# A change to a kernel

A Trainium2 kernel in raw Bass. Each change is traced through the code before it is run; then its result is given, and at the end why.

## The inputs

From the reference program:

~~~python
kernel_name = 'mk_gnn_preln_d1_gnn_r8_e9d974'
_drawn_inputs = setup_inputs
def setup_inputs(seed: int=0):
    np.random.seed(seed)
    _w = jnp.asarray
    def _rec_inputs():
        import jax
        import jax.numpy as jnp
        _gk = jax.random.key(seed)
        x = -0.0002928 + 1 * jax.random.normal(jax.random.fold_in(_gk, 1), (1250, 512), jnp.float32)
        _s = jax.random.randint(jax.random.fold_in(_gk, 2), (20000,), 0, 1250, jnp.int32)
        _d = jax.random.randint(jax.random.fold_in(_gk, 3), (20000,), 0, 1250, jnp.int32)
        _loop = jnp.arange(1250, dtype=jnp.int32)
        src = jnp.concatenate([_s, _d, _loop])
        dst = jnp.concatenate([_d, _s, _loop])
        _o = jnp.argsort(dst, stable=True)
        src = src[_o]
        dst = dst[_o]
        return (x, src, dst)
    x, src, dst = _rec_inputs()
    def _L0_gnn_setup():
        import jax, jax.numpy as jnp
        import numpy as np
        N, IN_DIM, OUT_DIM, H = (1024, 512, 512, 4)
        E = 16384
        HC = H * OUT_DIM
        key = jax.random.key(seed)
        ks = jax.random.split(key, 12)
        s = 1.0 / np.sqrt(IN_DIM)
        return {'x': jax.random.normal(ks[0], (N, IN_DIM), dtype=jnp.float32), 'edge_index': jax.random.randint(ks[1], (2, E), 0, N, dtype=jnp.int64), 'Wq': jax.random.normal(ks[2], (IN_DIM, HC), dtype=jnp.float32) * s, 'bq': jnp.zeros((HC,), dtype=jnp.float32), 'Wk': jax.random.normal(ks[3], (IN_DIM, HC), dtype=jnp.float32) * s, 'bk': jnp.zeros((HC,), dtype=jnp.float32), 'Wv': jax.random.normal(ks[4], (IN_DIM, HC), dtype=jnp.float32) * s, 'bv': jnp.zeros((HC,), dtype=jnp.float32), 'Wskip': jax.random.normal(ks[5], (IN_DIM, HC), dtype=jnp.float32) * s, 'bskip': jnp.zeros((HC,), dtype=jnp.float32), 'Wlin': jax.random.normal(ks[6], (HC, OUT_DIM), dtype=jnp.float32) / np.sqrt(HC), 'blin': jnp.zeros((OUT_DIM,), dtype=jnp.float32), 'gamma': jnp.ones((OUT_DIM,), dtype=jnp.float32), 'beta': jnp.zeros((OUT_DIM,), dtype=jnp.float32)}
    _L0_gnn_all = _L0_gnn_setup()
    _L0_gnn_in = {k: v for k, v in _L0_gnn_all.items() if k in ('Wq', 'bq', 'Wk', 'bk', 'Wv', 'bv', 'Wskip', 'bskip', 'Wlin', 'blin', 'gamma', 'beta')}
    del _L0_gnn_all
    return {'x': x, 'src': src, 'dst': dst, 'L0_gnn_Wq': _L0_gnn_in['Wq'], 'L0_gnn_bq': _L0_gnn_in['bq'], 'L0_gnn_Wk': _L0_gnn_in['Wk'], 'L0_gnn_bk': _L0_gnn_in['bk'], 'L0_gnn_Wv': _L0_gnn_in['Wv'], 'L0_gnn_bv': _L0_gnn_in['bv'], 'L0_gnn_Wskip': _L0_gnn_in['Wskip'], 'L0_gnn_bskip': _L0_gnn_in['bskip'], 'L0_gnn_Wlin': _L0_gnn_in['Wlin'], 'L0_gnn_blin': _L0_gnn_in['blin'], 'L0_gnn_gamma': _L0_gnn_in['gamma'], 'L0_gnn_beta': _L0_gnn_in['beta']}
def setup_inputs(seed=0):
    import zlib
    import numpy as np
    out = dict(_drawn_inputs(seed))
    spreads = {'L0_gnn_bq': (0.0, 0.8),
     'L0_gnn_bk': (0.0, 0.8),
     'L0_gnn_bv': (0.0, 0.1),
     'L0_gnn_bskip': (0.0, 0.1),
     'L0_gnn_blin': (0.0, 0.1),
     'L0_gnn_gamma': (1.0, 0.2),
     'L0_gnn_beta': (0.0, 0.1)}
    factors = {}
    for name, (base, spread) in spreads.items():
        noise = np.random.default_rng([zlib.crc32(name.encode()), seed]).standard_normal(out[name].shape)
        drawn = base * np.exp(spread * noise) if base else spread * noise
        out[name] = jnp.asarray(drawn.astype(out[name].dtype))
    for name, factor in factors.items():
        out[name] = (out[name] * factor).astype(out[name].dtype)
    return out
~~~

## The kernel

This version passes the check below. Parts that the changes do not touch are left out, as marked.

~~~python
from contextlib import ExitStack
import concourse.bass as bass
from concourse import mybir
F32 = mybir.dt.float32
F32R = mybir.dt.float32r
F16 = mybir.dt.float16
I16 = mybir.dt.int16
I32 = mybir.dt.int32
ALU = mybir.AluOpType
ACT = mybir.ActivationFunctionType
AX_X = mybir.AxisListType.X
RMAX = bass.bass_isa.ReduceOp.max
P = 128
N = 1250
D = 512
H = 4
KT = D // P
NT = (N + P - 1) // P
NP = NT * P
LAST = N - (NT - 1) * P
E = 41250
EP = 125
CH = E // EP
J = 10
PARTS = 2
JP = J // PARTS
TB = 3
CB = CH // TB
DIV_SHIFT = 14
DIV = (1 << DIV_SHIFT) // J + 1
assert all((n * DIV) >> DIV_SHIFT == n // J for n in range(CH + J)) and (CH + J) * DIV < 1 << 24
SLOTS = 2
WIN_SLOTS = SLOTS + 2
WIN = 32
NW = NP // WIN
SB = (N + 3) // 4
SBP = SB + SB % 2
SCALE = float(D) ** -0.5
BIG = 1e30
COUNT_SCALE = 4.0
NONE = 2.0 ** -60
NONE_SCALE = 2e28
EPS = 1e-5
CH_N = [(0, 512), (512, 1024), (1024, N)]
X_PARTS = [(0, NT // 2), (NT // 2, NT - 1)]
TG = [(0, 4), (4, 8), (8, NT)]
def rows_of(s):
    return P if s < NT - 1 else LAST
def three(nc, out, l_hi, l_lo, r_hi, r_lo, start, stop):
    nc.tensor.matmul(out, l_hi, r_hi, start=start, stop=False, skip_group_check=True)
    nc.tensor.matmul(out, l_hi, r_lo, start=False, stop=False, skip_group_check=True)
    return nc.tensor.matmul(out, l_lo, r_hi, start=False, stop=stop, skip_group_check=True)
QM, KM, VM, LM, SM = range(5)
NAMES = ("Wq", "Wk", "Wv", "Wl", "Ws")
PAIR = {QM: 0, KM: 1, VM: 2, LM: 3, SM: 2}
WORK = ([("M", 0)], [("M", 1), ("M", 2)], [("M", 3)], [("uw", 0)], [("A", 0)], [("A", 1), ("A", 2)],
        [("A", 3), ("turn", 0)], [("vs", 0)], [("B", 0), ("B", 1)], [("B", 2), ("B", 3)])
RAW = {KM: (1, 3, 0), QM: (1, 3, 1), LM: (1, 3, 2), VM: (0, 2, 0), SM: (0, 2, 1)}
SPLIT = {1: ((VM, 0),), 2: ((LM, 0),), 4: ((KM, 1),), 7: ((SM, 0),), 8: ((QM, 1),)}
FETCH = {0: ((VM, 0), (LM, 0)), 2: ((SM, 0),), 3: ((KM, 1),), 6: ((QM, 1),)}
IN_BANKS = [(kind, m) for work in WORK for kind, m in work if kind != "B"]
WH = NW // H
TILE_WINS = P // WIN
UNROLL = 2
MOST_GROUPS = NW * (CH // J)
def fold_and_count(nc, io, keep, dram, sem):
    with ExitStack() as ctx:
        sb = lambda name, shape, dt: ctx.enter_context(nc.sbuf_tensor(name, shape, dt))
        raw = [sb(f"raw{j}", [P, KT, D], F32) for j in range(2)]
        w_hi = [keep["m_hi"]] + [sb(f"w_hi{m}", [P, KT, D], F32R) for m in range(1, 4)]
        w_lo = [keep["m_lo"]] + [sb(f"w_lo{m}", [P, KT, D], F32R) for m in range(1, 4)]
        o_hi, o_lo = keep["a_hi"], keep["a_lo"]
        xs = sb("xs", [P, NT, D], F32)
        zero = sb("zero_r", [P, D], F32R)
        ones = sb("ones", [P, P], F32)
        zero16 = sb("zero16", [EP, SB], F16)
# ... lines 77 to 105 left out
        with ExitStack() as early:
            tmp = lambda name, dt: early.enter_context(nc.sbuf_tensor(name, [EP, CH], dt))
            src_i, dst_i, dw_i = (tmp(name, I32) for name in ("src_i", "dst_i", "dw_i"))
            srcf, dstf, dwf, blk = (tmp(name, F32) for name in ("srcf", "dstf", "dwf", "blk"))
        hot_key = sb("hot_key", [EP, SLOTS, J, P], F16)
        hot_col = sb("hot_col", [EP, SLOTS, J, SBP], F16)
        flat = xs[:, :, :].rearrange("p t d -> p (t d)")
        logs = [flat[:, s * 4 * SB:(s + 1) * 4 * SB] for s in range(2)]
        uw_rows = flat[0:4, 8 * SB:8 * SB + D]
        vs_rows = flat[0:4, 8 * SB + D:8 * SB + 2 * D]
        prod = [ctx.enter_context(nc.psum_tensor(f"prod{j}", [P, D], F32)) for j in range(2)]
        bps = [ctx.enter_context(nc.psum_tensor(f"bps{m}", [P, D], F32)) for m in range(KT)]
        wbank = [ctx.enter_context(nc.psum_tensor(f"wbank{k}", [P, D], F32)) for k in range(2)]
        win = [b[:, 0:SB] for b in wbank]
        dots = wbank[0][:, 448:448 + H]
        hps = [b[:, :].rearrange("p (c n) -> p c n", c=KT) for b in prod + bps[:2]]
        gps = [bps[b][0:CB, 0:EP] for b in range(TB)]
        edges_in, bias_in, row_in = sem("edges_in"), sem("bias_in"), sem("row_in")
        x_in = [sem(f"x_in{k}") for k in range(len(X_PARTS) + 1)]
# ... lines 125 to 128 left out
                                                         sem("vals_done"), sem("rng_done"))
        vs_turn, vs_cleared, dve_turn = sem("vs_turn"), sem("vs_cleared"), sem("dve_turn")
        stats_done, var_done, std_done, norm_done = sem("stats_done"), sem("var_done"), sem("std_done"), sem("norm_done")
        h_done, ht_done, ht_hi, ht_lo = sem("h_done"), sem("ht_done"), sem("ht_hi_done"), sem("ht_lo_done")
        w_hi_done = [sem(f"w_hi_done{m}") for m in range(5)]
        w_lo_done = [sem(f"w_lo_done{m}") for m in range(5)]
        eye_added = sem("eye_added")
        bias_ready, dots_done = sem("bias_ready"), sem("dots_done")
# ... lines 137 to 145 left out
        logs_done, masked = sem("logs_done"), sem("masked")
# ... lines 147 to 149 left out
        def schedule():
            for hh in range(UNROLL):
                for i in range(WH):
                    yield hh * WH + i, hh, i
        TILES = UNROLL * WH // TILE_WINS
        SLOT_USES = (TILES + 1) // 2, TILES // 2
        MASK_AT = {min(TILE_WINS * (tile + 1) + 1, UNROLL * WH - 1): tile for tile in range(TILES)}
        def slot_uses(rd, tile):
            return SLOT_USES[tile % 2] * rd + tile // 2
        def raw_uses(h, m):
            return RAW[m][1] * h + RAW[m][2]
        def of_head(rd, hh, following):
            h = UNROLL * rd + hh + following
            return h, (h % H if following and hh == UNROLL - 1 else h)
        def quarters(h, kind, m):
            return 8 * h + (0 if kind == "M" else 4) + m
        def in_bank(hh, kind, m):
            n = len(IN_BANKS) * hh + IN_BANKS.index((kind, m))
            return prod[n % 2], n
        PER_ROUND = UNROLL * len(IN_BANKS)
        def done_before(h, kind=None, m=0):
            return len(IN_BANKS) * (h + 1) + (IN_BANKS.index((kind, m)) + 1 if kind else 0)
# ... lines 172 to 215 left out
            def iota(out, pattern, base=0, step=0):
                nc.gpsimd.iota(out, pattern=pattern, base=base, channel_multiplier=step,
                               allow_small_or_imprecise_dtypes=True).then_inc(consts, 1)
# ... lines 219 to 230 left out
            def split_lo(h, m):
                pool.wait_ge(w_hi_done[m], h + 1)
                nc.gpsimd.tensor_tensor(w_lo[PAIR[m]][:, :, :], raw[RAW[m][0]][:, :, :],
                                        w_hi[PAIR[m]][:, :, :].bitcast(F32), ALU.subtract).then_inc(w_lo_done[m], 1)
                pool.wait_ge(w_lo_done[m], h + 1)
                pool.sem_inc(raw_free[RAW[m][0]], 1)
# ... lines 237 to 247 left out
        def _(act):
            def split_hi(h, m):
                act.wait_ge(raw_in[RAW[m][0]], 16 * raw_uses(h, m) + 16)
                if m in (QM, KM):
                    act.wait_ge(prod_done, done_before(h - 1, "uw"))
                elif m == SM:
                    act.wait_ge(prod_done, done_before(h, "A", KT - 1))
                else:
                    act.wait_ge(b_part, h + 1)
                if m == LM:
                    act.wait_ge(eye_added, h + 1)
                nc.scalar.copy(w_hi[PAIR[m]][:, :, :], raw[RAW[m][0]][:, :, :]).then_inc(w_hi_done[m], 1)
            def store(taken, lows, m, to):
                act.wait_ge(prod_hi, taken)
                act.wait_ge(prod_lo, lows)
                act.dma_start(to(0)[:, m, :], o_hi[:, m, :].bitcast(F32)).then_inc(stored[m], 16)
                act.dma_start(to(1)[:, m, :], o_lo[:, m, :].bitcast(F32)).then_inc(stored[m], 16)
            def take_product(rd, hh, kind, m):
                bank, n = in_bank(hh, kind, m)
                act.wait_ge(prod_done, done_before(UNROLL * rd) + n + 1)
                act.wait_ge(stored[m], 32 * (2 * (UNROLL * rd + hh) + (kind == "A")) + 32)
                nc.scalar.copy(o_hi[:, m, :], bank[:, :]).then_inc(prod_hi, 1)
            act.sem_inc(logs_done, 2)
            for m in range(KT):
# ... lines 272 to 274 left out
            nc.scalar.activation(std[:, :], std[:, :], ACT.Sqrt).then_inc(std_done, 1)
            act.wait_ge(norm_done, 1)
            for t in range(NT):
                nc.scalar.activation(xs[:, t, :], xs[:, t, :], ACT.Relu, bias=nmr[:, t:t + 1],
                                     scale=rstd[:, t:t + 1]).then_inc(h_done, 1)
                if t >= 1:
                    act.wait_ge(ht_done, t)
                    nc.scalar.copy(keep["hT_hi"][:, :, (t - 1) * P:t * P], hps[(t - 1) % len(hps)]).then_inc(ht_hi, 1)
            act.wait_ge(ht_done, NT)
            nc.scalar.copy(keep["hT_hi"][:, :, (NT - 1) * P:NP], hps[(NT - 1) % len(hps)]).then_inc(ht_hi, 1)
            split_hi(0, QM)
            act.wait_ge(tiny_done, 1)
            act.wait_ge(bias_ready, 1)
            with act.Fori(0, H // UNROLL) as rd:
                pending = []
                act.wait_ge(prod_done, done_before(UNROLL * rd))
                act.sem_inc(act_turn, 1)
                nc.scalar.copy(bias_now[:, :, :, :], bias_r[:, bass.ds(UNROLL * KT * rd, UNROLL * KT)]).then_inc(now_ready, 1)
                for wi, hh, i in schedule():
                    h = UNROLL * rd + hh
# ... lines 295 to 313 left out
                        if kind in "MA":
                            take_product(rd, hh, kind, m)
            act.wait_ge(b_done, 1)
            for m in range(KT):
                act.wait_ge(stored[m], 16 * 4 * H + 32)
                nc.scalar.copy(o_hi[:, m, :], bps[m][:, :]).then_inc(prod_hi, 1)
            act.wait_ge(rows_done, 1)
            nc.scalar.copy(keep["v_row"][:, :], prod[0][:, :])
        @block.vector
        def _(dve):
# ... lines 324 to 326 left out
            def sums_of_x(tiles):
                for _ in range(tiles):
                    t = rows_left.pop(0)
                    if t in arrivals:
                        dve.wait_ge(x_in[arrivals[t]], 16)
                    nc.vector.bn_stats(stats[:, t, :], xs[:, t, :]).then_inc(stats_done, 1)
            def step(ins, tiles=0):
                count[0] += 1
                ins.then_inc(step_d, 1)
                sums_of_x(tiles)
                dve.wait_ge(step_d, count[0])
            dve.sem_inc(ht_lo, len(hps))
            dve.sem_inc(prod_lo, 2)
            dve.wait_ge(edges_in, 32)
            step(nc.vector.tensor_scalar(dw_i[:, :], dst_i[:, :], 5, None, ALU.arith_shift_right))
# ... lines 342 to 353 left out
                nc.vector.tensor_reduce(ends[:, b, 0:1], gps[b], AX_X, ALU.min)
                last = nc.vector.tensor_reduce(ends[:, b, 1:2], gps[b], AX_X, ALU.max)
            step(last, 1)
            dve.wait_ge(consts, 12)
            for b in range(TB):
                last = nc.vector.tensor_scalar(flag0[:, b, :], win_i[:, :], ends[:, b, 0:1], None, ALU.is_ge)
            step(last, 1)
# ... lines 361 to 395 left out
            step(last)
            nc.vector.tensor_scalar(std[:, :], mv[:, :, 1], EPS, None, ALU.add).then_inc(var_done, 1)
            dve.wait_ge(std_done, 1)
            step(nc.vector.reciprocal(rstd[:, :], std[:, :]))
            nc.vector.scalar_tensor_tensor(out=nmr[:, :], in0=mv[:, :, 0], scalar=-1.0, in1=rstd[:, :],
                                           op0=ALU.mult, op1=ALU.mult).then_inc(norm_done, 1)
            dve.wait_ge(rng_done, 1)
            step(nc.vector.tensor_scalar(first_chunk[:, :], rng[0:1, 0, :], -1.0, float(CH), ALU.mult, ALU.add))
# ... lines 404 to 409 left out
            nc.vector.tensor_tensor(win_range[:, 1, :], to_last[:, :], first_chunk[:, :], ALU.add)
            nc.vector.tensor_copy(win_range[:, 0, :], first_chunk[:, :]).then_inc(ranges_ready, 1)
            dve.wait_ge(dots_done, 1)
            nc.vector.tensor_copy(keep["bqbk"][:, :], dots)
            dve.wait_ge(ranges_ready, 1)
            turns = [dve.alloc_register(f"dve_turn{k}") for k in range(SLOTS)]
            for turn in turns:
                dve.reg_mov(turn, 1)
            def keys_of(w, slot):
                nc.vector.tensor_scalar(win_iota[:, slot, :], iota_key[:, :], win_key[:, bass.ds(w, 1)], None, ALU.add
                                        ).then_inc(win_keys, 1)
            keys_of(0, 0)
            for t in range(NT):
                dve.wait_ge(ht_hi, t + 1)
                nc.vector.tensor_tensor(keep["hT_lo"][:, :, t * P:(t + 1) * P], hps[t % len(hps)],
                                        keep["hT_hi"][:, :, t * P:(t + 1) * P].bitcast(F32),
                                        ALU.subtract).then_inc(ht_lo, 1)
            nc.vector.memset(vs_rows, 0.0).then_inc(vs_cleared, 1)
            with dve.Fori(0, H // UNROLL) as rd:
                pending = []
# ... lines 430 to 436 left out
                            last = nc.vector.scalar_tensor_tensor(out=d, in0=keep["ident"][:, :],
                                                                  scalar=first[:, bass.ds(h, 1)], in1=d,
                                                                  op0=ALU.mult, op1=ALU.add)
# ... lines 440 to 503 left out
        def _(pe):
            def product(out, a, b, m, start, stop):
                a, b = PAIR[a], PAIR[b]
                for c in range(KT):
                    last = three(nc, out, w_hi[a][:, c, m * P:(m + 1) * P], w_lo[a][:, c, m * P:(m + 1) * P],
                                 w_hi[b][:, c, :], w_lo[b][:, c, :], start and c == 0, stop and c == KT - 1)
                return last
            def bias_rows(out, hh, group, matrix, start, stop):
                for c in range(KT):
                    for half, w in enumerate((w_hi, w_lo)):
                        last = nc.tensor.matmul(out[0:4, :], bias_now[:, hh * KT + c, group, :], w[PAIR[matrix]][:, c, :],
                                                start=start and c == 0 and half == 0,
                                                stop=stop and c == KT - 1 and half == 1, skip_group_check=True)
                return last
# ... lines 518 to 554 left out
                last = nc.tensor.transpose(gps[b], dwf[:, b * CB:(b + 1) * CB], keep["ident"][0:EP, 0:EP])
            last.then_inc(gt_done, 1)
            pe.wait_ge(bias_ready, 1)
            nc.tensor.matmul(dots, ones[:, :], bkq4[:, :], start=True, stop=True).then_inc(dots_done, 1)
            for t in range(NT):
                pe.wait_ge(h_done, t + 1)
                pe.wait_ge(ht_lo, t + 1)
                for c in range(KT):
                    last = nc.tensor.transpose(hps[t % len(hps)][:, c, :], xs[:, t, c * P:(c + 1) * P], keep["ident"][:, :])
                last.then_inc(ht_done, 1)
            pe.wait_ge(ht_lo, NT + len(hps))
            pe.wait_ge(ranges_ready, 1)
            for m in range(KT):
                nc.tensor.matmul(bps[m][:, :], zero[:, 0:P], zero[:, :], start=True, stop=False, skip_group_check=True)
# ... lines 569 to 598 left out
            nc.tensor.matmul(prod[0][:, :], pick_v[:, :], vs_rows, start=True, stop=True)
            nc.tensor.matmul(prod[1][:, :], pick_s[:, :], vs_rows, start=True, stop=True).then_inc(rows_done, 1)
def attend(nc, io, keep, dram, sem):
    with ExitStack() as ctx:
        sb = lambda name, shape, dt: ctx.enter_context(nc.sbuf_tensor(name, shape, dt))
        m_r = [keep["m_hi"], keep["m_lo"]]
        a_r = [keep["a_hi"], keep["a_lo"]]
        g_r = [sb(f"g_{x}", [P, NT, D], F32R) for x in ("hi", "lo")]
        qt_r = [sb(f"qt_{x}", [P, KT, P], F32R) for x in ("hi", "lo")]
        pt_r = [sb(f"pt_{x}", [P, NT, P], F32R) for x in ("hi", "lo")]
        q = sb("q", [P, KT, NP], F32)
        y = sb("y", [P, NT, D], F32)
        probs = sb("probs", [P, N], F32)
        logs = sb("logs_in", [P, N], F32)
        w_r = sb("w_r", [P, KT, 2, H], F32R)
        r = sb("r", [P, H * NT], F32)
        r2 = sb("r2", [P, NT, 2 * H], F32)
        r3 = sb("r3", [P, NT, H], F32)
# ... lines 617 to 624 left out
        rstd = sb("rstd2", [P, NT], F32)
        nmr = sb("nmr2", [P, NT], F32)
        x = q[:, :, :].rearrange("p c n -> p (c n)").rearrange("p (t d) -> p t d", t=NT)
        h_r = (keep["hT_hi"], keep["hT_lo"])
        sps = ctx.enter_context(nc.psum_tensor("sps", [P, 3 * 512], F32))
        tps = [ctx.enter_context(nc.psum_tensor(f"tps{g}", [P, 4, P], F32)) for g in range(len(TG))]
        wps = [ctx.enter_context(nc.psum_tensor(f"wps{b}", [P, 512], F32)) for b in range(2)]
# ... lines 632 to 638 left out
        w_r_done, r_done, r_out, r_turned, r_ready = (sem("w_r_done"), sem("r_done"), sem("r_out"), sem("r_turned"),
                                                      sem("r_ready"))
        chain, mx_done, amax_done, total_done, share_done = (sem("chain"), sem("mx_done"), sem("amax_done"),
                                                           sem("total_done"), sem("share_done"))
        m_ready, q_padded = sem("m_ready"), sem("q_padded")
        u_done, row_turn, r2_cleared = sem("u_done"), sem("row_turn"), sem("r2_cleared")
        st_done, yb_done = sem("st_done"), sem("yb_done")
        var_done, std_done, norm_ready = sem("var_done"), sem("std_done2"), sem("norm_ready")
        z_done, zg_done, xb_done, out_early, out_late, out_stored = (
            sem("z_done"), sem("zg_done"), sem("xb_done"), sem("out_early"), sem("out_late"), sem("out_stored"))
        block = ctx.enter_context(nc.Block())
        W0, W1, START = 11 + NT, 11, NT // 2
        R_ROWS, R_TURN = 3, 7
        EARLY = NT - 3
        BATCHES = [(0, EARLY), (EARLY, NT - 1), (NT - 1, NT)]
        def use(h, i):
            return START + (W0, W1)[i % 2] * h + i // 2
        def use_pv(h, t):
            return START + W0 * h + 11 + t
        @block.sync
        def _(sp):
# ... lines 660 to 667 left out
            for start, end in ((0, NT // 2), (NT // 2, NT - 1)):
                sp.dma_start(x[:, start:end, :], io["x"][start * P:end * P, :].rearrange("(t p) d -> p t d", p=P)
                             ).then_inc(x_in, 16)
            sp.dma_start(x[0:LAST, NT - 1, :], io["x"][(NT - 1) * P:N, :]).then_inc(x_in, 16)
            with sp.Fori(0, EARLY) as t:
                sp.wait_ge(out_early, t + 1)
# ... lines 674 to 703 left out
        def _(pe):
            def scores(c, n):
                a, b = CH_N[c]
                for k in range(KT):
                    last = three(nc, sps[:, a:b], qt_r[0][:, k, :], qt_r[1][:, k, :], h_r[0][:, k, a:b],
                                 h_r[1][:, k, a:b], k == 0, k == KT - 1)
                if c == len(CH_N) - 1:
                    last.then_inc(s_done, 1)
            def transposes(g, n):
                pe.wait_ge(pt_lo, 3 * n + g + 1)
                a, b = TG[g]
                for s in range(a, b):
                    last = nc.tensor.transpose(tps[g][0:rows_of(s), s - a, :], probs[:, s * P:s * P + rows_of(s)],
                                               keep["ident"][:, :])
                last.then_inc(t_done, 1)
            def apply(h, t, n):
                pe.wait_ge(w_free[0], use_pv(h, t) + 1)
                pe.wait_ge(g_lo, NT * h + NT)
                for g, (a, b) in enumerate(TG):
                    pe.wait_ge(pt_lo, 3 * n + g + 4)
                    for s in range(a, b):
                        p = rows_of(s)
                        last = three(nc, wps[0][:, :], pt_r[0][0:p, s, :], pt_r[1][0:p, s, :], g_r[0][0:p, s, :],
                                     g_r[1][0:p, s, :], s == 0, s == NT - 1)
                last.then_inc(w_done[0], 1)
            def rows_times(s, i, before):
                b = i % 2
                pe.wait_ge(w_free[b], before + 1)
                for k in range(KT):
                    last = three(nc, wps[b][:, :], h_r[0][:, k, s * P:(s + 1) * P], h_r[1][:, k, s * P:(s + 1) * P],
                                 a_r[0][:, k, :], a_r[1][:, k, :], k == 0, k == KT - 1)
                last.then_inc(w_done[b], 1)
            pe.sem_inc(s_done, 1)
            pe.sem_inc(m_ready, 1)
            for s in range(NT):
                if s == R_ROWS:
                    pe.wait_ge(w_r_done, 1)
                    for a, b in CH_N:
                        for k in range(KT):
                            for half in range(2):
                                last = nc.tensor.matmul(sps[0:2 * H, a:b], w_r[:, k, :, :].rearrange("p a h -> p (a h)"),
                                                        h_r[half][:, k, a:b], start=(k == 0 and half == 0),
                                                        stop=(k == KT - 1 and half == 1))
                    last.then_inc(r_done, 1)
                if s == R_TURN:
                    pe.wait_ge(r_out, 1)
                    for t in range(NT):
                        last = nc.tensor.transpose(tps[0][0:rows_of(t), 0, t * 2 * H:(t + 1) * 2 * H],
                                                   probs[0:2 * H, t * P:t * P + rows_of(t)], keep["ident"][0:2 * H, 0:2 * H])
                    last.then_inc(r_turned, 1)
                rows_times(s, s, s // 2)
            pe.wait_ge(w_done[1], START)
            pe.sem_inc(a_used, 1)
            pe.wait_ge(r_ready, 1)
            with pe.Fori(0, H) as h:
                pe.wait_ge(m_ready, h + 1)
                for m in range(KT):
# ... lines 761 to 770 left out
                pe.wait_ge(a_in, 32 * h + 32)
                for s in range(NT // 2):
                    rows_times(s, 12 + s, use(h, 12 + s))
                pe.wait_ge(qt_lo, NT * h + 1)
                for c in range(len(CH_N)):
                    scores(c, NT * h)
                for s in range(NT // 2, NT):
# ... lines 778 to 795 left out
        def _(act):
            def q_hi(h, t, n):
                act.wait_ge(s_done, n + 1)
                nc.scalar.copy(qt_r[0][:, :, :], q[:, :, bass.ds(t * P, P)]).then_inc(qt_hi, 1)
            def softmax(n):
                act.wait_ge(shift_done, n + 1)
                nc.scalar.activation(probs[:, :], sps[:, 0:N], ACT.Exp, bias=shift[:, :],
                                     accum_out=den[:, :]).then_inc(exp_done, 1)
            def take_g(h, s):
                i = 12 + s
                act.wait_ge(w_done[i % 2], use(h, i) + 1)
                nc.scalar.copy(g_r[0][:, s, :], wps[i % 2][:, :]).then_inc(g_hi, 1)
            def take_pt(n):
                for g, (a, b) in enumerate(TG):
                    act.wait_ge(t_done, 3 * n + g + 1)
                    whole = [s for s in range(a, b) if rows_of(s) == P]
                    z = a + len(whole)
                    last = nc.scalar.copy(pt_r[0][:, a:z, :], tps[g][:, 0:z - a, :])
                    if z < b:
                        last = nc.scalar.copy(pt_r[0][0:LAST, z, :], tps[g][0:LAST, z - a, :])
                    last.then_inc(pt_hi, 1)
            act.sem_inc(w_free[0], 1)
            act.sem_inc(w_free[1], 1)
            act.wait_ge(q_padded, 1)
            def start_head(h):
                nc.scalar.mul(u[:, :], keep["uw"][:, 0:KT, bass.ds(h, 1)].rearrange("p c a -> p (c a)"), SCALE
                              ).then_inc(u_done, 1)
                act.wait_ge(u_done, h + 1)
                for m in range(KT):
                    for c, (a, b) in enumerate(CH_N):
                        i = 3 * m + c
                        act.wait_ge(w_done[i % 2], use(h, i) + 1)
                        nc.scalar.activation(q[:, m, a:b], wps[i % 2][:, 0:b - a], ACT.Identity,
                                             bias=u[:, m:m + 1], scale=SCALE).then_inc(w_free[i % 2], 1)
                act.wait_ge(w_free[0], use(h, 10) + 2)
                act.wait_ge(w_free[1], use(h, 11) + 2)
                q_hi(h, 0, NT * h)
                for s in range(NT // 2):
                    take_g(h, s)
                q_hi(h, 1, NT * h + 1)
                take_g(h, NT // 2)
                softmax(NT * h)
                for s in range(NT // 2 + 1, NT):
                    take_g(h, s)
            def step(h, t):
                n = NT * h + t
                take_pt(n)
                q_hi(h, t + 2, n + 2)
                softmax(n + 1)
            def batch_std(b):
                start, end = BATCHES[b]
                act.wait_ge(var_done, b + 1)
                nc.scalar.activation(std[:, start:end], std[:, start:end], ACT.Sqrt).then_inc(std_done, 1)
                act.wait_ge(norm_ready, b + 1)
            def z(start, end):
                for t in range(start, end):
                    nc.scalar.activation(y[:, t, :], y[:, t, :], ACT.Identity, bias=nmr[:, t:t + 1],
                                         scale=rstd[:, t:t + 1]).then_inc(z_done, 1)
# ... lines 854 to 876 left out
        def _(dve):
            def q_lo(t, n):
                dve.wait_ge(qt_hi, n + 1)
                nc.vector.tensor_tensor(qt_r[1][:, :, :], q[:, :, bass.ds(t * P, P)], qt_r[0][:, :, :].bitcast(F32),
                                        ALU.subtract).then_inc(qt_lo, 1)
# ... lines 882 to 894 left out
            def split_g(h, s):
                i = 12 + s
                dve.wait_ge(g_hi, NT * h + s + 1)
                nc.vector.tensor_tensor(g_r[1][:, s, :], wps[i % 2][:, :], g_r[0][:, s, :].bitcast(F32),
                                        ALU.subtract).then_inc(w_free[i % 2], 1)
                if s == NT - 1:
                    dve.wait_ge(w_free[1], use(h, 21) + 2)
                    dve.sem_inc(g_lo, NT)
            def split_pt(n):
                for g, (a, b) in enumerate(TG):
                    dve.wait_ge(pt_hi, 3 * n + g + 1)
                    z = a + len([s for s in range(a, b) if rows_of(s) == P])
                    last = nc.vector.tensor_tensor(pt_r[1][:, a:z, :], tps[g][:, 0:z - a, :],
                                                   pt_r[0][:, a:z, :].bitcast(F32), ALU.subtract)
                    if z < b:
                        last = nc.vector.tensor_tensor(pt_r[1][0:LAST, z, :], tps[g][0:LAST, z - a, :],
                                                       pt_r[0][0:LAST, z, :].bitcast(F32), ALU.subtract)
                    last.then_inc(pt_lo, 1)
            def take_share(t, n):
                dve.wait_ge(exp_done, n + 1)
                nc.vector.tensor_scalar(has[:, bass.ds(t, 1)], den[:, :], 0.0, None, ALU.is_gt)
                nc.vector.tensor_scalar(total[:, :], den[:, :], 2.0 ** -60, None, ALU.max).then_inc(total_done, 1)
                dve.wait_ge(total_done, n + 1)
                nc.vector.reciprocal(share[:, :], total[:, :]).then_inc(share_done, 1)
            def add_head(h, t, n):
                dve.wait_ge(share_done, n + 2)
                dve.wait_ge(w_done[0], use_pv(h, t) + 1)
                yt = y[:, bass.ds(t, 1), :].rearrange("p a d -> p (a d)")
                nc.vector.scalar_tensor_tensor(out=yt, in0=wps[0][:, :], scalar=share[:, :], in1=yt, op0=ALU.mult,
                                               op1=ALU.add).then_inc(w_free[0], 1)
            count = [0]
            def step(ins):
                count[0] += 1
                ins.then_inc(chain, 1)
                dve.wait_ge(chain, count[0])
# ... lines 930 to 933 left out
            step(nc.vector.tensor_copy(w_r[:, :, 0, :], w))
            nc.vector.tensor_tensor(w_r[:, :, 1, :], w, w_r[:, :, 0, :].bitcast(F32), ALU.subtract).then_inc(w_r_done, 1)
            nc.vector.memset(r2[:, :, :], 0.0).then_inc(r2_cleared, 1)
            for s in range(NT):
                if s == R_ROWS:
                    dve.wait_ge(r_done, 1)
                    nc.vector.tensor_copy(probs[0:2 * H, :], sps[0:2 * H, 0:N]).then_inc(r_out, 1)
                if s == R_TURN:
                    dve.wait_ge(r_turned, 1)
                    dve.wait_ge(r2_cleared, 1)
                    turned = tps[0][:, 0, 0:2 * H * NT].rearrange("p (t a) -> p t a", t=NT)
                    nc.vector.tensor_copy(r2[:, 0:NT - 1, :], turned[:, 0:NT - 1, :])
                    step(nc.vector.tensor_copy(r2[0:LAST, NT - 1, :], turned[0:LAST, NT - 1, :]))
                    step(nc.vector.tensor_tensor(r3[:, :, :], r2[:, :, 0:H], r2[:, :, H:2 * H], ALU.add))
                    for h in range(H):
                        last = nc.vector.tensor_scalar(r[:, h * NT:(h + 1) * NT], r3[:, :, h], keep["bqbk"][:, h:h + 1],
                                                       SCALE, ALU.add, ALU.mult)
                    last.then_inc(r_ready, 1)
                dve.wait_ge(w_done[s % 2], s // 2 + 1)
                nc.vector.tensor_tensor(y[:, s, :], wps[s % 2][:, :], keep["s_row"][:, :], ALU.add
                                        ).then_inc(w_free[s % 2], 1)
            dve.wait_ge(r_ready, 1)
            def start_head(h):
                q_lo(0, NT * h)
                for s in range(NT // 2):
                    split_g(h, s)
                row_max(NT * h)
                q_lo(1, NT * h + 1)
                for s in range(NT // 2, NT):
                    split_g(h, s)
            def tile_stats(t):
                dve.wait_ge(w_free[0], use_pv(H - 1, t) + 2)
                yt = y[:, bass.ds(t, 1), :].rearrange("p a d -> p (a d)")
                nc.vector.scalar_tensor_tensor(out=yt, in0=keep["v_row"][:, :], scalar=has[:, bass.ds(t, 1)], in1=yt,
                                               op0=ALU.mult, op1=ALU.add).then_inc(yb_done, 1)
                dve.wait_ge(yb_done, t + 1)
                nc.vector.bn_stats(stats[:, bass.ds(t, 1), :].rearrange("p a b -> p (a b)"), yt).then_inc(st_done, 1)
            def batch_var(b):
                start, end = BATCHES[b]
                dve.wait_ge(st_done, end)
                for t in range(start, end):
                    last = nc.vector.bn_aggr(mv[:, t, :], stats[:, t, :])
                step(last)
                nc.vector.tensor_scalar(std[:, start:end], mv[:, start:end, 1], EPS, None, ALU.add).then_inc(var_done, 1)
            def batch_norm(b):
                start, end = BATCHES[b]
                dve.wait_ge(std_done, b + 1)
                step(nc.vector.reciprocal(rstd[:, start:end], std[:, start:end]))
                nc.vector.scalar_tensor_tensor(out=nmr[:, start:end], in0=mv[:, start:end, 0], scalar=-1.0,
                                               in1=rstd[:, start:end], op0=ALU.mult, op1=ALU.mult).then_inc(norm_ready, 1)
            def times_gamma(t):
                p = rows_of(t)
                dve.wait_ge(z_done, t + 1)
                nc.vector.tensor_tensor(y[0:p, t, :], y[0:p, t, :], gamma[0:p, :], ALU.mult).then_inc(zg_done, 1)
            def finish(t):
                times_gamma(t)
                dve.wait_ge(zg_done, t + 1)
                dve.wait_ge(xb_done, t + 1)
                p = rows_of(t)
                nc.vector.tensor_tensor(y[0:p, t, :], y[0:p, t, :], x[0:p, t, :], ALU.add).then_inc(out_late, 1)
# ... lines 994 to 1050 left out
def build(nc, io):
    with ExitStack() as ctx:
        keep_sb = lambda name, shape, dt: ctx.enter_context(nc.sbuf_tensor(name, shape, dt))
        sem = lambda name: ctx.enter_context(nc.semaphore(name))
        keep = {
            "hT_hi": keep_sb("hT_hi", [P, KT, NP], F32R),
            "hT_lo": keep_sb("hT_lo", [P, KT, NP], F32R),
            "m_hi": keep_sb("m_hi", [P, KT, D], F32R),
            "m_lo": keep_sb("m_lo", [P, KT, D], F32R),
            "a_hi": keep_sb("a_hi", [P, KT, D], F32R),
            "a_lo": keep_sb("a_lo", [P, KT, D], F32R),
            "ident": keep_sb("ident", [P, P], F32),
            "uw": keep_sb("uw", [P, 2 * KT, H], F32),
            "bqbk": keep_sb("bqbk", [P, H], F32),
# ... lines 1065 to 1067 left out
        r32 = lambda name, shape: nc.dram_tensor(name, shape, F32).ap()
        dram = {
            "M": r32("M_parts", [H, 2, P, KT, D]),
            "A": r32("A_parts", [H, 2, P, KT, D]),
            "L": nc.dram_tensor("log_counts", [NT, P, N], F32).ap(),
        }
        with ExitStack() as sems:
            fold_and_count(nc, io, keep, dram, lambda name: sems.enter_context(nc.semaphore(name)))
        attend(nc, io, keep, dram, sem)
def kernel(x, src, dst, L0_gnn_Wq, L0_gnn_bq, L0_gnn_Wk, L0_gnn_bk, L0_gnn_Wv, L0_gnn_bv, L0_gnn_Wskip, L0_gnn_bskip,
# ... lines 1078 to 1093 left out
    io = {name: nc.dram_tensor(f"in_{name}", a.shape, mybir.dt.from_np(a.dtype), kind="ExternalInput").ap()
          for name, a in arrays.items()}
    io["out"] = nc.dram_tensor("out", (N, D), F32, kind="ExternalOutput").ap()
# ... lines 1097 to 1100 left out
~~~

## The check

Each version is built for the chip and then run in the instruction-level simulator with its race detector on. The run must end, and the outputs must be finite and agree with the reference within bounds. A version can fail by a data race, a semaphore race, a deadlock, NaN or inf, wrong values, a read of memory that it has not written, or a refusal by the build. The simulator fills memory that was never written with NaN and refuses most reads of bytes that still belong to an earlier tile. The race detector takes semaphore waits and drains, with what follows from them, as order. Queue order serves between TensorE's matmuls and transposes, except in the row-tile case below; on another engine it does not order a compute instruction's write after an earlier compute instruction's read, whatever the distance. It also counts as data races, when nothing orders them, two engines on one PSUM bank and 32-partition quadrant, reads included; two matmuls from different row tiles of one tiling mode into one bank and quadrant; and two Pool instructions in which different Q7 cores both read or both write the same 16 partitions, the cores being counted from each operand's start partition. A wait on an engine's compute instruction covers its earlier compute instructions. Most reads of SBUF or PSUM bytes last written under another tensor's name are refused, padding included.

## Change 1, to the kernel above

~~~diff
--- before.py
+++ after.py
@@ -70,7 +70,7 @@
         w_hi = [keep["m_hi"]] + [sb(f"w_hi{m}", [P, KT, D], F32R) for m in range(1, 4)]
         w_lo = [keep["m_lo"]] + [sb(f"w_lo{m}", [P, KT, D], F32R) for m in range(1, 4)]
         o_hi, o_lo = keep["a_hi"], keep["a_lo"]
-        xs = sb("xs", [P, NT, D], F32)
+        xs = keep["h"]
         zero = sb("zero_r", [P, D], F32R)
         ones = sb("ones", [P, P], F32)
         zero16 = sb("zero16", [EP, SB], F16)
@@ -109,7 +109,7 @@
             srcf, dstf, dwf, blk = (tmp(name, F32) for name in ("srcf", "dstf", "dwf", "blk"))
         hot_key = sb("hot_key", [EP, SLOTS, J, P], F16)
         hot_col = sb("hot_col", [EP, SLOTS, J, SBP], F16)
-        flat = xs[:, :, :].rearrange("p t d -> p (t d)")
+        flat = sb("logs_and_rows", [P, 8 * SB + 2 * D], F32)
         logs = [flat[:, s * 4 * SB:(s + 1) * 4 * SB] for s in range(2)]
         uw_rows = flat[0:4, 8 * SB:8 * SB + D]
         vs_rows = flat[0:4, 8 * SB + D:8 * SB + 2 * D]
@@ -118,7 +118,6 @@
         wbank = [ctx.enter_context(nc.psum_tensor(f"wbank{k}", [P, D], F32)) for k in range(2)]
         win = [b[:, 0:SB] for b in wbank]
         dots = wbank[0][:, 448:448 + H]
-        hps = [b[:, :].rearrange("p (c n) -> p c n", c=KT) for b in prod + bps[:2]]
         gps = [bps[b][0:CB, 0:EP] for b in range(TB)]
         edges_in, bias_in, row_in = sem("edges_in"), sem("bias_in"), sem("row_in")
         x_in = [sem(f"x_in{k}") for k in range(len(X_PARTS) + 1)]
@@ -129,7 +128,7 @@
                                                          sem("vals_done"), sem("rng_done"))
         vs_turn, vs_cleared, dve_turn = sem("vs_turn"), sem("vs_cleared"), sem("dve_turn")
         stats_done, var_done, std_done, norm_done = sem("stats_done"), sem("var_done"), sem("std_done"), sem("norm_done")
-        h_done, ht_done, ht_hi, ht_lo = sem("h_done"), sem("ht_done"), sem("ht_hi_done"), sem("ht_lo_done")
+        h_done, gt_read, dots_taken = sem("h_done"), sem("gt_read"), sem("dots_taken")
         w_hi_done = [sem(f"w_hi_done{m}") for m in range(5)]
         w_lo_done = [sem(f"w_lo_done{m}") for m in range(5)]
         eye_added = sem("eye_added")
@@ -275,14 +274,10 @@
             nc.scalar.activation(std[:, :], std[:, :], ACT.Sqrt).then_inc(std_done, 1)
             act.wait_ge(norm_done, 1)
             for t in range(NT):
+                if t == NT // 2:
+                    split_hi(0, QM)
                 nc.scalar.activation(xs[:, t, :], xs[:, t, :], ACT.Relu, bias=nmr[:, t:t + 1],
                                      scale=rstd[:, t:t + 1]).then_inc(h_done, 1)
-                if t >= 1:
-                    act.wait_ge(ht_done, t)
-                    nc.scalar.copy(keep["hT_hi"][:, :, (t - 1) * P:t * P], hps[(t - 1) % len(hps)]).then_inc(ht_hi, 1)
-            act.wait_ge(ht_done, NT)
-            nc.scalar.copy(keep["hT_hi"][:, :, (NT - 1) * P:NP], hps[(NT - 1) % len(hps)]).then_inc(ht_hi, 1)
-            split_hi(0, QM)
             act.wait_ge(tiny_done, 1)
             act.wait_ge(bias_ready, 1)
             with act.Fori(0, H // UNROLL) as rd:
@@ -314,6 +309,7 @@
                         if kind in "MA":
                             take_product(rd, hh, kind, m)
             act.wait_ge(b_done, 1)
+            act.wait_ge(h_done, NT)
             for m in range(KT):
                 act.wait_ge(stored[m], 16 * 4 * H + 32)
                 nc.scalar.copy(o_hi[:, m, :], bps[m][:, :]).then_inc(prod_hi, 1)
@@ -335,7 +331,6 @@
                 ins.then_inc(step_d, 1)
                 sums_of_x(tiles)
                 dve.wait_ge(step_d, count[0])
-            dve.sem_inc(ht_lo, len(hps))
             dve.sem_inc(prod_lo, 2)
             dve.wait_ge(edges_in, 32)
             step(nc.vector.tensor_scalar(dw_i[:, :], dst_i[:, :], 5, None, ALU.arith_shift_right))
@@ -354,6 +349,7 @@
                 nc.vector.tensor_reduce(ends[:, b, 0:1], gps[b], AX_X, ALU.min)
                 last = nc.vector.tensor_reduce(ends[:, b, 1:2], gps[b], AX_X, ALU.max)
             step(last, 1)
+            dve.sem_inc(gt_read, 1)
             dve.wait_ge(consts, 12)
             for b in range(TB):
                 last = nc.vector.tensor_scalar(flag0[:, b, :], win_i[:, :], ends[:, b, 0:1], None, ALU.is_ge)
@@ -410,7 +406,7 @@
             nc.vector.tensor_tensor(win_range[:, 1, :], to_last[:, :], first_chunk[:, :], ALU.add)
             nc.vector.tensor_copy(win_range[:, 0, :], first_chunk[:, :]).then_inc(ranges_ready, 1)
             dve.wait_ge(dots_done, 1)
-            nc.vector.tensor_copy(keep["bqbk"][:, :], dots)
+            nc.vector.tensor_copy(keep["bqbk"][:, :], dots).then_inc(dots_taken, 1)
             dve.wait_ge(ranges_ready, 1)
             turns = [dve.alloc_register(f"dve_turn{k}") for k in range(SLOTS)]
             for turn in turns:
@@ -419,11 +415,6 @@
                 nc.vector.tensor_scalar(win_iota[:, slot, :], iota_key[:, :], win_key[:, bass.ds(w, 1)], None, ALU.add
                                         ).then_inc(win_keys, 1)
             keys_of(0, 0)
-            for t in range(NT):
-                dve.wait_ge(ht_hi, t + 1)
-                nc.vector.tensor_tensor(keep["hT_lo"][:, :, t * P:(t + 1) * P], hps[t % len(hps)],
-                                        keep["hT_hi"][:, :, t * P:(t + 1) * P].bitcast(F32),
-                                        ALU.subtract).then_inc(ht_lo, 1)
             nc.vector.memset(vs_rows, 0.0).then_inc(vs_cleared, 1)
             with dve.Fori(0, H // UNROLL) as rd:
                 pending = []
@@ -556,13 +547,8 @@
             last.then_inc(gt_done, 1)
             pe.wait_ge(bias_ready, 1)
             nc.tensor.matmul(dots, ones[:, :], bkq4[:, :], start=True, stop=True).then_inc(dots_done, 1)
-            for t in range(NT):
-                pe.wait_ge(h_done, t + 1)
-                pe.wait_ge(ht_lo, t + 1)
-                for c in range(KT):
-                    last = nc.tensor.transpose(hps[t % len(hps)][:, c, :], xs[:, t, c * P:(c + 1) * P], keep["ident"][:, :])
-                last.then_inc(ht_done, 1)
-            pe.wait_ge(ht_lo, NT + len(hps))
+            pe.wait_ge(gt_read, 1)
+            pe.wait_ge(dots_taken, 1)
             pe.wait_ge(ranges_ready, 1)
             for m in range(KT):
                 nc.tensor.matmul(bps[m][:, :], zero[:, 0:P], zero[:, :], start=True, stop=False, skip_group_check=True)
@@ -607,7 +593,7 @@
         qt_r = [sb(f"qt_{x}", [P, KT, P], F32R) for x in ("hi", "lo")]
         pt_r = [sb(f"pt_{x}", [P, NT, P], F32R) for x in ("hi", "lo")]
         q = sb("q", [P, KT, NP], F32)
-        y = sb("y", [P, NT, D], F32)
+        y = keep["h"]
         probs = sb("probs", [P, N], F32)
         logs = sb("logs_in", [P, N], F32)
         w_r = sb("w_r", [P, KT, 2, H], F32R)
@@ -625,7 +611,7 @@
         rstd = sb("rstd2", [P, NT], F32)
         nmr = sb("nmr2", [P, NT], F32)
         x = q[:, :, :].rearrange("p c n -> p (c n)").rearrange("p (t d) -> p t d", t=NT)
-        h_r = (keep["hT_hi"], keep["hT_lo"])
+        h_r = [sb(f"hT_{x}", [P, KT, NP], F32R) for x in ("hi", "lo")]
         sps = ctx.enter_context(nc.psum_tensor("sps", [P, 3 * 512], F32))
         tps = [ctx.enter_context(nc.psum_tensor(f"tps{g}", [P, 4, P], F32)) for g in range(len(TG))]
         wps = [ctx.enter_context(nc.psum_tensor(f"wps{b}", [P, 512], F32)) for b in range(2)]
@@ -641,6 +627,7 @@
         chain, mx_done, amax_done, total_done, share_done = (sem("chain"), sem("mx_done"), sem("amax_done"),
                                                            sem("total_done"), sem("share_done"))
         m_ready, q_padded = sem("m_ready"), sem("q_padded")
+        ht_done, ht_hi, ht_lo = sem("ht_done"), sem("ht_hi_done"), sem("ht_lo_done")
         u_done, row_turn, r2_cleared = sem("u_done"), sem("row_turn"), sem("r2_cleared")
         st_done, yb_done = sem("st_done"), sem("yb_done")
         var_done, std_done, norm_ready = sem("var_done"), sem("std_done2"), sem("norm_ready")
@@ -648,7 +635,7 @@
             sem("z_done"), sem("zg_done"), sem("xb_done"), sem("out_early"), sem("out_late"), sem("out_stored"))
         block = ctx.enter_context(nc.Block())
         W0, W1, START = 11 + NT, 11, NT // 2
-        R_ROWS, R_TURN = 3, 7
+        hps = tps[1:]
         EARLY = NT - 3
         BATCHES = [(0, EARLY), (EARLY, NT - 1), (NT - 1, NT)]
         def use(h, i):
@@ -735,8 +722,17 @@
                 last.then_inc(w_done[b], 1)
             pe.sem_inc(s_done, 1)
             pe.sem_inc(m_ready, 1)
+            def turn_h(t):
+                pe.wait_ge(ht_lo, t + 1)
+                for c in range(KT):
+                    last = nc.tensor.transpose(hps[t % 2][:, c, :], y[:, t, c * P:(c + 1) * P], keep["ident"][:, :])
+                last.then_inc(ht_done, 1)
+            pe.sem_inc(ht_lo, 2)
+            turn_h(0)
+            turn_h(1)
             for s in range(NT):
-                if s == R_ROWS:
+                if s == NT - 1:
+                    pe.wait_ge(ht_lo, NT + 2)
                     pe.wait_ge(w_r_done, 1)
                     for a, b in CH_N:
                         for k in range(KT):
@@ -745,16 +741,17 @@
                                                         h_r[half][:, k, a:b], start=(k == 0 and half == 0),
                                                         stop=(k == KT - 1 and half == 1))
                     last.then_inc(r_done, 1)
-                if s == R_TURN:
-                    pe.wait_ge(r_out, 1)
-                    for t in range(NT):
-                        last = nc.tensor.transpose(tps[0][0:rows_of(t), 0, t * 2 * H:(t + 1) * 2 * H],
-                                                   probs[0:2 * H, t * P:t * P + rows_of(t)], keep["ident"][0:2 * H, 0:2 * H])
-                    last.then_inc(r_turned, 1)
+                pe.wait_ge(ht_lo, s + 3)
                 rows_times(s, s, s // 2)
+                if s + 2 < NT:
+                    turn_h(s + 2)
+            pe.wait_ge(r_out, 1)
+            for t in range(NT):
+                last = nc.tensor.transpose(tps[0][0:rows_of(t), 0, t * 2 * H:(t + 1) * 2 * H],
+                                           probs[0:2 * H, t * P:t * P + rows_of(t)], keep["ident"][0:2 * H, 0:2 * H])
+            last.then_inc(r_turned, 1)
             pe.wait_ge(w_done[1], START)
             pe.sem_inc(a_used, 1)
-            pe.wait_ge(r_ready, 1)
             with pe.Fori(0, H) as h:
                 pe.wait_ge(m_ready, h + 1)
                 for m in range(KT):
@@ -771,6 +768,7 @@
                 pe.wait_ge(a_in, 32 * h + 32)
                 for s in range(NT // 2):
                     rows_times(s, 12 + s, use(h, 12 + s))
+                pe.wait_ge(r_ready, 1)
                 pe.wait_ge(qt_lo, NT * h + 1)
                 for c in range(len(CH_N)):
                     scores(c, NT * h)
@@ -816,6 +814,9 @@
                     last.then_inc(pt_hi, 1)
             act.sem_inc(w_free[0], 1)
             act.sem_inc(w_free[1], 1)
+            for t in range(NT):
+                act.wait_ge(ht_done, t + 1)
+                nc.scalar.copy(h_r[0][:, :, t * P:(t + 1) * P], hps[t % 2][:, :, :]).then_inc(ht_hi, 1)
             act.wait_ge(q_padded, 1)
             def start_head(h):
                 nc.scalar.mul(u[:, :], keep["uw"][:, 0:KT, bass.ds(h, 1)].rearrange("p c a -> p (c a)"), SCALE
@@ -934,24 +935,31 @@
             step(nc.vector.tensor_copy(w_r[:, :, 0, :], w))
             nc.vector.tensor_tensor(w_r[:, :, 1, :], w, w_r[:, :, 0, :].bitcast(F32), ALU.subtract).then_inc(w_r_done, 1)
             nc.vector.memset(r2[:, :, :], 0.0).then_inc(r2_cleared, 1)
+            def h_lo(t):
+                dve.wait_ge(ht_hi, t + 1)
+                nc.vector.tensor_tensor(h_r[1][:, :, t * P:(t + 1) * P], hps[t % 2][:, :, :],
+                                        h_r[0][:, :, t * P:(t + 1) * P].bitcast(F32), ALU.subtract).then_inc(ht_lo, 1)
+            h_lo(0)
+            h_lo(1)
             for s in range(NT):
-                if s == R_ROWS:
+                if s == NT - 1:
                     dve.wait_ge(r_done, 1)
                     nc.vector.tensor_copy(probs[0:2 * H, :], sps[0:2 * H, 0:N]).then_inc(r_out, 1)
-                if s == R_TURN:
-                    dve.wait_ge(r_turned, 1)
-                    dve.wait_ge(r2_cleared, 1)
-                    turned = tps[0][:, 0, 0:2 * H * NT].rearrange("p (t a) -> p t a", t=NT)
-                    nc.vector.tensor_copy(r2[:, 0:NT - 1, :], turned[:, 0:NT - 1, :])
-                    step(nc.vector.tensor_copy(r2[0:LAST, NT - 1, :], turned[0:LAST, NT - 1, :]))
-                    step(nc.vector.tensor_tensor(r3[:, :, :], r2[:, :, 0:H], r2[:, :, H:2 * H], ALU.add))
-                    for h in range(H):
-                        last = nc.vector.tensor_scalar(r[:, h * NT:(h + 1) * NT], r3[:, :, h], keep["bqbk"][:, h:h + 1],
-                                                       SCALE, ALU.add, ALU.mult)
-                    last.then_inc(r_ready, 1)
                 dve.wait_ge(w_done[s % 2], s // 2 + 1)
                 nc.vector.tensor_tensor(y[:, s, :], wps[s % 2][:, :], keep["s_row"][:, :], ALU.add
                                         ).then_inc(w_free[s % 2], 1)
+                if s + 2 < NT:
+                    h_lo(s + 2)
+            dve.wait_ge(r_turned, 1)
+            dve.wait_ge(r2_cleared, 1)
+            turned = tps[0][:, 0, 0:2 * H * NT].rearrange("p (t a) -> p t a", t=NT)
+            nc.vector.tensor_copy(r2[:, 0:NT - 1, :], turned[:, 0:NT - 1, :])
+            step(nc.vector.tensor_copy(r2[0:LAST, NT - 1, :], turned[0:LAST, NT - 1, :]))
+            step(nc.vector.tensor_tensor(r3[:, :, :], r2[:, :, 0:H], r2[:, :, H:2 * H], ALU.add))
+            for h in range(H):
+                last = nc.vector.tensor_scalar(r[:, h * NT:(h + 1) * NT], r3[:, :, h], keep["bqbk"][:, h:h + 1],
+                                               SCALE, ALU.add, ALU.mult)
+            last.then_inc(r_ready, 1)
             dve.wait_ge(r_ready, 1)
             def start_head(h):
                 q_lo(0, NT * h)
@@ -1053,8 +1061,7 @@
         keep_sb = lambda name, shape, dt: ctx.enter_context(nc.sbuf_tensor(name, shape, dt))
         sem = lambda name: ctx.enter_context(nc.semaphore(name))
         keep = {
-            "hT_hi": keep_sb("hT_hi", [P, KT, NP], F32R),
-            "hT_lo": keep_sb("hT_lo", [P, KT, NP], F32R),
+            "h": keep_sb("h", [P, NT, D], F32),
             "m_hi": keep_sb("m_hi", [P, KT, D], F32R),
             "m_lo": keep_sb("m_lo", [P, KT, D], F32R),
             "a_hi": keep_sb("a_hi", [P, KT, D], F32R),
~~~

### Trace

1. The hunks, in order.
- Fold: `xs` becomes `keep["h"]`. `flat` becomes its own tensor `logs_and_rows`, 3528 floats wide.
- Fold's `hps` goes, with the `ht_*` semaphores. `gt_read` and `dots_taken` arrive.
- ACT: `split_hi(0, QM)` moves to t == 5. The hT copies go, and a final wait on `h_done` is added.
- DVE: the hT_lo loop and the pre-increment go. `gt_read` follows the `gps` reductions, and the `bqbk` copy increments `dots_taken`.
- PE: the ten tile transposes go, replaced by two waits.
- Attend: `y` is `keep["h"]`, `h_r` is local, and `hps = tps[1:]`. PE, ACT and DVE gain the turn of h. The r rows move to s == 9, their transposes move after the loop, and the `r_ready` wait moves before `scores`.
- Build: `hT_hi` and `hT_lo` leave keep, and `h` enters.

2. Space, per partition. In attend, 40960 B of hT leave keep and return as `h_r`, while 20480 B of `y` leave and return as `h`: zero growth. In fold, hT (40960) leaves and `flat` (14112) arrives, while `xs` only changes owner. That is a fall. PSUM in attend is 3 + 3 + 2 = 8 banks, unchanged, and fold drops only views.

3. Does `flat` expose bytes formerly initialised as xs? `vs_rows` is cleared by `nc.vector.memset(vs_rows, 0.0)` over its 4 rows and 512 columns. `uw_rows` is a [4, 512] view, and `bias_rows` fills `out[0:4, :]` completely. The log slots are 4·313 = 1252 columns. The printed lines show no read wider than those. The writers of logs and `uw_rows` are omitted. The xs padding rows remain in the same tensor object that all fold code names, so their initialisation follows the alias.

4. Which waits went with fold's transposes? The first new writes are the zero matmuls into `bps[0..3]`. `gps` lives in bps 0..2 and DVE reads it with the two reductions. `step(last, 1)` waits on `step_d` before `dve.sem_inc(gt_read, 1)`, so the increment means that the reads completed, and `pe.wait_ge(gt_read, 1)` closes it. `dots` is in wbank[0]. Its reader now carries `.then_inc(dots_taken, 1)`, and PE waits for it before the counting matmuls. The operand `zero` was formerly covered through DVE. `ranges_ready` still comes from DVE after `consts` 12 and after `std_done`, so that route survives. Early hidden uses of `prod` are not shown; `bias_ready` and `ranges_ready` remain as waits.

5. Can the earlier `split_hi(0, QM)` block? It waits for raw_in[1] ≥ 16·1 + 16 = 32, and for prod_done ≥ 5 from `done_before(-1, "uw")`. The same waits existed before. PE no longer needs `h_done`: `gt_read`, `dots_taken` and `ranges_ready` depend on DVE, whose last need of ACT is `std_done`, before t = 0. No cycle appears among the printed lines. The destination is `m_hi`, separate from `h`.

6. Is normalised h safe across the phases? ACT writes ten tiles and later executes `act.wait_ge(h_done, NT)`, with 10 increments available. Attend's PE reads `y` with no semaphore, so it rests on the block boundary. `keep["v_row"]` and `bqbk` also pass between phases there; the wait on `h_done` already establishes completion on ACT before its block ends. DVE's `bn_stats` reads precede the in-place Relu through `norm_done`.

7. Run the turn of h. PE adds 2 to `ht_lo`. Turn 0 needs 1 and turn 1 needs 2, both already met by PE's own increment. DVE's first increment depends on `ht_done`, hence follows that addition, so the mixed owners leave no ambiguous wait. Turn 0 uses tps[1], turn 1 tps[2]. ACT copies after `ht_done` t+1, and DVE subtracts after `ht_hi` t+1, so the two never read one bank together unordered.
At s = 0 PE waits for 3: h_lo(0) is complete, so `rows_times` has both halves; then turn 2 reuses tps[1] under the same value. At s = 5 it waits for 8, meaning h_lo(5), and turn 7 reuses the bank of tile 5. At s = 9 it waits for 12, all ten subtractions.

8. Does DVE's addition destroy h too soon? For s = 0 it writes `y[:, 0, :]` after w_done[0] ≥ 1. That increment comes from a matmul later in PE order than turn 0; the Trainium skill's TensorE page states that matmuls complete in program order. At s = 9, w_done[1] ≥ 5 likewise follows turn 9. Other tiles of h are untouched.

9. Deadlock at the tail? h_lo(9) is issued in DVE iteration 7, before PE needs 12. DVE iteration 8 needs rows 8, which PE issued before its s = 9 work. DVE iteration 9 first waits `r_done`; PE gives it without needing iteration 9, with `w_r_done` set before the loop. Then `r_out` is incremented, DVE waits for rows 9, PE issues them, and PE's `r_out` wait is met. Finally DVE waits `r_turned`. The order closes.

10. Moved `r_ready`. Before it, PE's head-zero work goes to wps. The printed `rows_times` uses `use(h, i)`, and lines 761 to 770 are omitted. Base 5 plus one preload agrees with five DVE additions per bank: w_free is 6, as needed by use(0,0)+1. sps is read by the `r_out` copy and tps[0] by `turned`. Both reads precede `r_ready`, and `scores` comes after it. The softmax write of `probs` waits for `shift_done`, produced by DVE after `r_turned`, so PE's small transposes have finished reading.

11. Shapes: hps is [128, 4, 128] and each h_r slice is the same. Transposes are fp32 to fp32 PSUM. The r transpose fills 10·8 = 80 of 128 columns. `a_used` follows w_done[1] ≥ 5, rows 9, so reloading `a_r` cannot overtake the skip product.

12. The riskiest new access is DVE's overwrite of h through `y`. It is closed by `dve.wait_ge(w_done[s % 2], s // 2 + 1)`, with PE's `pe.wait_ge(ht_lo, s + 3)` closing the companion bank reuse. The remaining doubt is the omitted early uses of PSUM and of `flat`. The forecast is that the check is passed.

Verdict before the run: it passes the check (chance of passing: 83 in 100).

### Result

The version passed the check.

## Why change 1 passed

A near version failed with a data race:

~~~text
PsumBankConflict: PSUM bank conflict (core 0): PE WRITE(wbank0) and the earlier DVE READ(wbank0) both use PSUM bank 6, partitions 0-31, and nothing orders them: the earlier instruction is DVE instruction #83 and engine PE is only synchronized with DVE instructions through #82.
Prior Instruction I-1040 : DVE TensorCopy wait:S[dots_done]>=1 out=[dt.float32@bqbk_set:[[4, 128], [1, 4]]] in=[dt.float32@wbank0_set+448:[[512, 128], [1, 4]]] 
[cut]
~~~

From that version to this one:

~~~diff
--- before.py
+++ after.py
@@ -129,5 +129,5 @@
         vs_turn, vs_cleared, dve_turn = sem("vs_turn"), sem("vs_cleared"), sem("dve_turn")
         stats_done, var_done, std_done, norm_done = sem("stats_done"), sem("var_done"), sem("std_done"), sem("norm_done")
-        h_done, gt_read = sem("h_done"), sem("gt_read")
+        h_done, gt_read, dots_taken = sem("h_done"), sem("gt_read"), sem("dots_taken")
         w_hi_done = [sem(f"w_hi_done{m}") for m in range(5)]
         w_lo_done = [sem(f"w_lo_done{m}") for m in range(5)]
@@ -407,5 +407,5 @@
             nc.vector.tensor_copy(win_range[:, 0, :], first_chunk[:, :]).then_inc(ranges_ready, 1)
             dve.wait_ge(dots_done, 1)
-            nc.vector.tensor_copy(keep["bqbk"][:, :], dots)
+            nc.vector.tensor_copy(keep["bqbk"][:, :], dots).then_inc(dots_taken, 1)
             dve.wait_ge(ranges_ready, 1)
             turns = [dve.alloc_register(f"dve_turn{k}") for k in range(SLOTS)]
@@ -549,4 +549,5 @@
             nc.tensor.matmul(dots, ones[:, :], bkq4[:, :], start=True, stop=True).then_inc(dots_done, 1)
             pe.wait_ge(gt_read, 1)
+            pe.wait_ge(dots_taken, 1)
             pe.wait_ge(ranges_ready, 1)
             for m in range(KT):
~~~

The weak place is `dots`, which is `wbank[0][:, 448:448 + H]`. DVE reads it into `keep["bqbk"]`, and PE writes that bank again later.

Before the change, `pe.wait_ge(ht_lo, NT + len(hps))` (14) could be met only with the ten subtractions that DVE issued after that copy. A wait on an engine's compute instruction covers its earlier compute instructions, so the copy was ordered. The change removes this loop and wait.

`ranges_ready` cannot replace it, because its increment sits on the copy just before the `dots` copy. In the near version DVE #83 waits for `dots_done`, and PE is synchronized only through #82, a gap of one instruction. The message names bank 6, a DVE read and a PE write; the PE writer is cut off, likely a matmul into `wbank`.

`.then_inc(dots_taken, 1)` with `pe.wait_ge(dots_taken, 1)` orders that read before the write. `gt_read` does the same for `gps` in `bps[0]` to `bps[2]`.

The deciding rule, from the check's text and the message, is that two engines on one PSUM bank and 32-partition quadrant need an order, reads included. The Trainium skill's PSUM page gives the same rule and calls a collision a hardware error. A chip run of either version: not run.

The trace in hindsight. The forecast was right. Step 4 decided it: `dots` "is in wbank[0]. Its reader now carries `.then_inc(dots_taken, 1)`", exactly the pair that the near version lacked. Recounted and agreeing: 3528 floats and 14112 B, waits of 32 and 5 in step 5, `ht_lo` 3, 8 and 12 in step 7, `w_free` 6 in step 10, and 80 columns in step 11. Steps 3, 4, 5 and 10 rested in part on left-out lines: the writers of the logs, early uses of `prod`, PE's `prod_done` base, and `row_max` before `shift_done`. The pass settles in the simulator the doubt in step 12 over omitted early uses of PSUM and `flat`. Step 12 named the overwrite of h as riskiest; the near run shows that the `dots` read was a place that actually broke.

To carry over. When a change removes a loop whose final wait also covered earlier reads on the other engine, list every PSUM bank which that engine read before the loop. Check that a remaining wait is tied to a compute instruction at or after each such read, or to an increment behind a wait on one or behind an explicit drain that follows the read, not to the compute instruction just before the read.
